# A change to a kernel

A Trainium2 kernel in Tile. Each change is traced through the code before it is run; then its result is given, and at the end why.

## The inputs

From the reference program:

~~~python
kernel_name = 'mk_gnn_resnorm_d2_gnn_r8_e5a633'
~~~

The reference program's inputs, by name, type and shape:

~~~text
x: float32 [6250, 256]
src: int32 [100000]
dst: int32 [100000]
L0_gnn_weight: float32 [512, 256]
L0_gnn_bias: float32 [256]
L1_gnn_W_gc: float32 [256, 256]
L1_gnn_b_gc: float32 [256]
L1_gnn_W_res: float32 [256, 256]
L1_gnn_b_res: float32 [256]
L1_gnn_Wg: float32 [256, 64]
L1_gnn_bg: float32 [64]
L1_gnn_w1: float32 [64, 256, 512]
L1_gnn_b1: float32 [64, 512]
L1_gnn_w2: float32 [64, 512, 256]
L1_gnn_b2: float32 [64, 256]
L1_gnn_gamma: float32 [256]
L1_gnn_beta: float32 [256]
~~~

## The kernel

This version passes the check below. Parts that the changes do not touch are left out, as marked.

~~~python
from contextlib import ExitStack
import concourse.bass as bass
import concourse.tile as tile
from concourse import mybir
from concourse.bass import ds
from concourse.masks import make_identity
from concourse._compat import with_exitstack
F32 = mybir.dt.float32
F16 = mybir.dt.float16
BF16 = mybir.dt.bfloat16
I32 = mybir.dt.int32
AF = mybir.ActivationFunctionType
OP = mybir.AluOpType
AX = mybir.AxisListType
PSUM = bass.MemoryType.PSUM
DRAM = bass.MemoryType.DRAM
P = 128
N = 6250
D = 256
E = 100000
# ... lines 21 to 24 left out
NT = (N + P - 1) // P
NCH = (E + P - 1) // P
ETAIL = E - (NCH - 1) * P
NPAD = NT * P
ACH, DCH = 200, 264
DENSE, EDGE, MORE = 448, 384, 368
ND = (EDGE + MORE + P - 1) // P
# ... lines 32 to 41 left out
OHB = 4
RBUF = (4, 6)
SECOND = {"x1": 2, "pT": 1, "t2": 2, "pB": 1, "pC": 1}
DX = D + NEXP
LAYER = {"xw": 3, "xb": 3, "po": 2, "o": 5, "rv": 2, "h3": 2}
# ... lines 47 to 50 left out
def edge_groups(c0, c1, width, most):
    groups = []
    while c0 < c1:
        g = 1
        while g < min(most, c1 - c0):
            e0, e1 = c0 * P, (c0 + g + 1) * P
            per = E * E / (2.0 * N * e1)
            if N * (e1 / E) ** 2 - N * (e0 / E) ** 2 + 1 + 5 * (e1 - e0) ** 0.5 / per > width:
                break
            g += 1
        groups.append((c0, g))
        c0 += g
# ... lines 63 to 69 stand in the diff
        e = c0 * P
        low.append(N * (e / E) ** 2 - 2.0 * N * e / E ** 2 * 5 * (e * (1 - e / E)) ** 0.5)
    last = []
    for t in range(NT):
        j = len(GGRP) - 1
        while j > 0 and low[j] >= (t + 1) * P:
            j -= 1
        last.append(j)
    need = [max([0] + [(t + 1) * P for t in range(NT) if last[t] < j]) for j in range(len(GGRP))]
    return last, need
TLAST, GNEED = tile_groups()
# ... lines 81 to 89 stand in the diff
            due = sorted((q for q in self.queue if q[0] <= self.now), key=lambda q: q[:2])
            if not due:
                return
            self.queue.remove(due[0])
            due[0][2]()
    def drain(self):
        while self.queue:
            self.advance()
class Track:
    def __init__(self, items, begin, end):
        self.items, self.n, self.done, self.begin, self.end = iter(items), len(items), 0, begin, end
    def at(self, step):
        due = self.n if step >= self.end else self.n * max(0, step + 1 - self.begin) // (self.end - self.begin)
        while self.done < due:
# ... lines 104 to 128 left out
):
    nc = tc.nc
    def inclusive_sums(pool, start, n, tag):
        cur, step = start, 1
        while step < n:
# ... lines 134 to 138 left out
    def ceil_div_p(pool, res, v, shape, tag):
        i = pool.tile(shape, I32, name=f"{tag}_i")
        nc.vector.tensor_scalar(i, v, float(P - 1), None, op0=OP.add)
# ... lines 142 to 164 left out
    gp = gpctx.enter_context(tc.tile_pool(name="gp", bufs=1, side="right"))
    acc = gp.tile([P, 2, NACC], F32, name="acc")
    deg = gp.tile([P, NT], F32, name="deg")
# ... lines 168 to 172 left out
    with ExitStack() as gctx:
# ... lines 174 to 180 left out
        ep1 = ep1ctx.enter_context(tc.tile_pool(name="ep1", bufs=1))
# ... lines 182 to 211 left out
        nothing = ep1.tile([P, 512], F32, name="nothing")
# ... lines 213 to 221 left out
        with tc.tile_pool(name="pl", bufs=1) as pl, tc.tile_pool(name="pps", bufs=1, space=PSUM) as pps:
# ... lines 223 to 241 left out
            first = pl.tile([P, NCH], F32, name="first")
            nc.vector.tensor_copy(first.rearrange("p (k c) -> p k c", k=2), pfirst[:, :, :half])
            base = pl.tile([P, NCH], F32, name="base")
            late = pl.tile([P, DCH], F32, name="late")
            groups = [(c0, c0, g) for c0, g in DGRP] + [(c0, c0, g) for c0, g in GGRP]
            runs = []
            for i, (c0, col, g) in enumerate(groups):
                if runs and runs[-1][3] == g and i not in (len(DGRP), 0):
                    runs[-1][4] += 1
                else:
                    runs.append([i, c0, col, g, 1])
            gbase = pl.tile([P, ng], F32, name="gbase")
            of_gathered = [r for r in runs if r[0] >= len(DGRP)]
            of_counted = [r for r in runs if r[0] < len(DGRP)]
# ... lines 256 to 265 left out
            nc.vector.tensor_sub(rel[:, DCH:], dst_f[:, DCH:], base[:, DCH:])
# ... lines 267 to 269 left out
            wins = slice(len(DGRP), ng)
            nc.vector.tensor_copy(base_i[:, wins], gbase[0:1, wins])
            nc.vector.tensor_scalar(wdst[:, wins], gbase[:, wins], iota_p, None, op0=OP.add)
# ... lines 273 to 276 left out
            nc.vector.memset(near[:, NG:], OUTSIDE)
            nc.vector.tensor_copy(near[:, :NG], rel[:, DCH:])
# ... lines 279 to 281 left out
            least = pl.tile([P, len(DGRP)], F32, name="least")
            for k, (a, b, lo_, hi_) in enumerate(((0, len(AGRP), 0, DENSE), (len(AGRP), len(DGRP), EDGE, EDGE + MORE))):
                v = least[:, a:b]
                nc.vector.tensor_scalar(v, gbase[:, a:b], float(-lo_), 0.0, op0=OP.add, op1=OP.max)
                nc.vector.tensor_scalar_min(v, v, float(hi_ - lo_ - DWIN))
                nc.vector.tensor_copy(base_i[:, a:b], least[0:1, a:b])
                nc.vector.scalar_tensor_tensor(v, v, float(lo_), gbase[:, a:b], op0=OP.add, op1=OP.not_equal)
            nc.vector.tensor_reduce(bad[:, 2:3], least, AX.X, OP.max)
            nc.vector.tensor_tensor(late, dst_f[:, :DCH], first[:, 1 : DCH + 1], op=OP.is_gt)
            nc.vector.tensor_reduce(bad[:, 3:4], late, AX.X, OP.max)
            nc.vector.tensor_sub(rel[:, :DCH], dst_f[:, :DCH], base[:, :DCH])
            out_w = pl.tile([P, NCH], F32, name="out_w")
            nc.vector.tensor_scalar(out_w[:, :DCH], rel[:, :DCH], float(DWIN), None, op0=OP.is_ge)
            nc.vector.tensor_scalar(out_w[:, DCH:], rel[:, DCH:], float(P), None, op0=OP.is_ge)
            nc.vector.scalar_tensor_tensor(out_w, rel, 0.0, out_w, op0=OP.is_lt, op1=OP.add)
            real = pl.tile([P, 1], F32, name="real")
            nc.vector.tensor_scalar(real, iota_p, float(ETAIL), None, op0=OP.is_lt)
            nc.vector.tensor_mul(out_w[:, NCH - 1 :], out_w[:, NCH - 1 :], real)
            nc.vector.tensor_reduce(bad[:, 0:1], out_w, AX.X, OP.max)
            nc.vector.tensor_tensor(need, gbase[:, len(DGRP) :], need, op=OP.is_lt)
            nc.vector.tensor_reduce(bad[:, 1:2], need, AX.X, OP.max)
            nc.vector.tensor_reduce(doubt, bad, AX.X, OP.max)
            hi_i = pl.tile([P, NCH], I32, name="hi_i")
            nc.vector.tensor_single_scalar(hi_i, src_i, 7, op=OP.arith_shift_right)
            nc.vector.memset(hi[:, NCH:], OUTSIDE)
            nc.vector.memset(lo[:, NCH:], 0.0)
            nc.vector.tensor_copy(hi[:, :NCH], hi_i)
            lo_i = pl.tile([P, NCH], I32, name="lo_i")
            nc.vector.tensor_single_scalar(lo_i, src_i, P - 1, op=OP.bitwise_and)
            nc.vector.tensor_copy(lo[:, :NCH], lo_i)
            nc.vector.scalar_tensor_tensor(rel[:, :DCH], hi_i[:, :DCH], float(DWIN), rel[:, :DCH],
                                           op0=OP.mult, op1=OP.add)
            nc.vector.tensor_scalar(real, real, -OUTSIDE, OUTSIDE, op0=OP.mult, op1=OP.add)
            nc.vector.tensor_add(hi[:, NCH - 1 : NCH], hi[:, NCH - 1 : NCH], real)
        cv = core.rearrange("(p r) d -> p r d", p=P)
        fills = [cv[:, r0 : r0 + 14, :] for r0 in range(0, 2 * NT, 14)]
        ordered = {mybir.EngineType.PE, mybir.EngineType.DVE, mybir.EngineType.Activation, mybir.EngineType.SP}
        trips = []
# ... lines 320 to 326 stand in the diff
                if turned is not None:
                    turned()
            def add():
# ... lines 330 to 337 stand in the diff
            return oh
        def dense_product(steps, psd, parts, side, windows):
            pd = {(h, w): psd.tile([P, b - a], F32, name=f"pd{h}{w}") for h in range(2) for w, (_, a, b, _) in enumerate(windows)}
            nxt = []
            def one(t, half):
                while half == 0 and len(nxt) < 3 and t + len(nxt) < NT:
                    nxt.append(parts(t + len(nxt)))
# ... lines 345 to 352 left out
            def add():
# ... lines 354 to 357 left out
            return [lambda t=t, k=k: one(t, k) for t in range(NT) for k in range(2)] + [lambda: steps.after(1, add)]
# ... lines 359 to 362 left out
        def any_order(table, counts):
            with ExitStack() as c:
                wk = c.enter_context(tc.tile_pool(name="wkx", bufs=2))
                ps = c.enter_context(tc.tile_pool(name="psx", bufs=2, space=PSUM))
                with tc.For_i(0, trips[0], 1) as ch:
# ... lines 368 to 385 left out
                    for w0_ in range(0, NPAD, P):
                        tw = wk.tile([P, 1], F32, name="tw")
                        nc.vector.tensor_scalar(tw, to, float(-w0_), None, op0=OP.add)
                        oh = wk.tile([P, P], F32, name="ohx")
                        nc.vector.tensor_scalar(oh, iota_row, tw, None, op0=OP.is_equal)
                        px = ps.tile([P, 2, P], F32, name="px")
# ... lines 392 to 395 left out
                        if counts:
                            pc = ps.tile([P, NT], F32, name="pc")
                            nc.tensor.matmul(pc[:, 0:1], oh, ones[:, 0:1], start=True, stop=True)
                            a = deg[:, w0_ // P : w0_ // P + 1]
                            nc.vector.tensor_add(a, a, pc[:, 0:1])
        xtv = x_t.rearrange("(k p) n -> p k n", p=P)
        x3v = x3_rows.rearrange("n s c -> n (s c)")
        h3v = h3_rows.rearrange("n h s c -> n (h s c)")
        def held(free, name):
# ... lines 405 to 411 stand in the diff
            yield 2
            yield from held(free, "xb")
# ... lines 414 to 419 stand in the diff
                nc.tensor.matmul(po, agg(k), w0[:, 2 + k, :], start=(k == 0), stop=(k == 1))
            yield 2
            if used is not None:
                used()
            yield from held(free, "o")
            o = wk.tile([P, D], F32, name="o", bufs=LAYER["o"])
            nc.vector.scalar_tensor_tensor(o, po, rdeg, xw, op0=OP.mult, op1=OP.add)
            free["xw"] += 1
            free["po"] += 1
# ... lines 429 to 436 left out
            nc.vector.reciprocal(ss, ss)
            nc.vector.scalar_tensor_tensor(o, o, ss, xb, op0=OP.mult, op1=OP.add)
            free["xb"] += 1
# ... lines 440 to 446 left out
            nc.vector.reciprocal(sd, sd)
# ... lines 448 to 450 left out
            nc.sync.dma_start(x1_rows[row, :], o)
            yield from held(free, "h3")
# ... lines 453 to 455 left out
            nc.scalar.activation(part[0], ov, AF.Copy, scale=rsq_out)
            yield 2
            yield from held(free, "rv")
            rv = wk.tile([P, 2, P], F32, name="rv", bufs=LAYER["rv"])
            nc.vector.scalar_tensor_tensor(rv, ov, rsq_out, part[0], op0=OP.mult, op1=OP.subtract)
            free["o"] += 1
            yield 1
            nc.scalar.copy(part[1], rv)
            yield 1
            nc.vector.tensor_sub(part[2], rv, part[1])
            free["rv"] += 1
            yield 1
            nc.sync.dma_start(h3v[row, :], h3.rearrange("p h s c -> p (h s c)"))
            free["h3"] += 1
        def staged(steps, gen):
            def go():
                wait = next(gen, None)
                if wait is not None:
                    steps.after(wait, go)
            go()
        with ExitStack() as c:
            wk = c.enter_context(tc.tile_pool(name="wkg", bufs=2))
            ps1 = c.enter_context(tc.tile_pool(name="ps1", bufs=1, space=PSUM))
            ps2 = c.enter_context(tc.tile_pool(name="ps2", bufs=2, space=PSUM))
            nbuf, xgrp = 9, 0
            while GGRP[xgrp][0] - DCH < FIRST:
                xgrp += 1
            xch = GGRP[xgrp][0]
            bufs = []
            rsq_out = wk.tile([P, NT], F32, name="rsq_out", bufs=1)
            rdegs = wk.tile([P, NT], F32, name="rdegs", bufs=1)
            ohp = None
            steps = Steps()
            complete = [-1]
            free = dict(LAYER)
            def edge_rows(pool, ch, dt):
                oh = pool.tile([P, P], dt, name="oh")
                r = rel[:, ch : ch + 1]
                if dt == F32 and ch % 2 and ch - DCH > 12:
                    nc.vector.tensor_scalar(oh, iota_row, r, None, op0=OP.is_equal)
                else:
                    nc.scalar.activation(oh, iota_row, AF.Abs, bias=r, scale=-1.0)
                    nc.scalar.activation(oh, oh, AF.Relu, bias=ones[:, 0:1], scale=-1.0)
# ... lines 499 to 504 stand in the diff
                    ohw = wk.tile([P, P], F32, name="ohw", bufs=2)
                    nc.vector.tensor_scalar(ohw, iota_row, wlo[:, j : j + 1], None, op0=OP.is_equal)
# ... lines 507 to 517 stand in the diff
                def more_rows(ch):
                    if ch >= NCH:
                        return
                    i = ch - DCH
                    if ch < xch:
                        ready.append(edge_rows(ohf, ch, F32))
                    else:
                        if i % OHB == 0 or near_now[0] is None:
                            near_now[0] = near4(ohp, i - i % OHB)
                        ready.append(near_now[0][:, :, i % OHB])
                near_now = [None]
                with tc.tile_pool(name="stf", bufs=1, side="right") as stf, \
                        tc.tile_pool(name="ohf", bufs=6, side="right") as ohf:
# ... lines 531 to 533 left out
                    for i in range(ahead):
                        more_rows(DCH + i)
                    for g_, (c0, g) in enumerate(GGRP[:xgrp]):
                        po = ps2.tile([P, D + 1], F32, name="po")
                        for ch in range(c0, c0 + g):
# ... lines 539 to 542 left out
                            nc.tensor.matmul(po, ready.pop(0), r, start=(ch == c0), stop=(ch == c0 + g - 1))
                            if ch == c0 + g - 1:
                                group_end(g_, po)
                            yield ch - DCH
                for i in range(ahead):
                    more_rows(xch + i)
                for g_, (c0, g) in enumerate(GGRP):
                    if g_ < xgrp:
                        continue
                    po = ps2.tile([P, D + 1], F32, name="po")
                    for ch in range(c0, c0 + g):
# ... lines 554 to 556 left out
                        oh = ready.pop(0)
                        for s in (2, 0, 1) if ch == c0 else (0, 1, 2):
                            w = D + (s == 2)
                            nc.tensor.matmul(po[:, :w], oh, r[:, s * D : s * D + w], start=(ch == c0 and s == 2),
                                             stop=(ch == c0 + g - 1 and s == 2))
                        if ch == c0 + g - 1:
                            group_end(g_, po)
                        yield ch - DCH
            def three(wx, t0):
# ... lines 566 to 572 left out
                nc.scalar.copy(x3[:, :n, 0, :], v)
# ... lines 574 to 576 left out
                nc.scalar.copy(x3[:, :n, 1, :], v)
# ... lines 578 to 581 left out
            def own(wx, psx, t):
                row = slice(t * P, (t + 1) * P)
                tt = wx.tile([P, 2, P], F32, name="tt")
                nc.sync.dma_start(tt, xtv[:, :, row])
                yield 4
                po = psx.tile([P, D], F32, name="px")
                for k in range(2):
                    nc.tensor.matmul(po, tt[:, k, :], w0[:, k, :], start=(k == 0), stop=(k == 1))
                yield 2
                xw = wx.tile([P, D], F32, name="xwo")
                nc.scalar.copy(xw, po)
                yield 2
                nc.sync.dma_start(xw_rows[row, :], xw)
# ... lines 595 to 608 left out
            def counts(ohc, psa):
                where = {}
                for j, (c0, g) in enumerate(DGRP):
# ... lines 612 to 614 left out
                def prepare(ch):
                    if ch >= DCH:
# ... lines 617 to 622 left out
                def add(j, pa):
# ... lines 624 to 628 left out
                    nc.scalar.copy(adj[:, :, ds(b + 1, DWIN - 1)], pa[:, :, 1:])
                def one(ch):
                    for k in range(0, 3) if ch == 0 else (2,):
                        prepare(ch + k)
                    j, first, last = where[ch]
# ... lines 634 to 636 left out
                    nc.tensor.matmul(pa[0].rearrange("p t w -> p (t w)"), low, places.pop(ch), start=first, stop=last)
                    by_source(low, high)
                    if last:
                        steps.after(2, lambda pa=pa[0]: add(j, pa))
                return [lambda ch=ch: one(ch) for ch in range(DCH)]
            def sources():
                made = {}
                def prepare(c0):
                    if c0 < NCH:
# ... lines 646 to 650 left out
                def one(c0):
                    for k in (0, 1) if c0 == DCH else (1,):
                        prepare(c0 + k * OHB)
                    ohs, ohh = made.pop(c0)
                    for k in range(min(OHB, NCH - c0)):
                        by_source(ohs[:, :, k], ohh[:, :, k])
                return [lambda c0=c0: one(c0) for c0 in range(DCH, NCH, OHB)]
            def by_destination(psg):
# ... lines 659 to 666 left out
                def add():
                    for w, (_, _, n, t) in enumerate(pieces):
                        a = deg[:n, t : t + 1]
                        nc.vector.tensor_add(a, a, pg[:n, w : w + 1])
                return [lambda w=w, t0=t0: some(w, t0, min(t0 + 7, NT)) for w in range(len(pieces))
                        for t0 in range(0, NT, 7)] + [lambda: steps.after(2, add)]
            def out_degrees(ph, psf):
# ... lines 674 to 680 left out
                nc.vector.tensor_scalar_min(doubt, pf, 1.0)
                for k, n in enumerate((NCH, NT)):
                    nc.vector.tensor_scalar(extra[:, k : k + 1], doubt[0:1, :], float(n), None, op0=OP.mult)
                nc.vector.tensor_scalar(sound, doubt, -1.0, 1.0, op0=OP.mult, op1=OP.add)
                nc.vector.tensor_scalar_max(rsq_out, hist, 1.0)
                nc.scalar.activation(rsq_out, rsq_out, AF.Sqrt)
# ... lines 687 to 698 stand in the diff
                cx, ca, cb, hold, cd, cg = (ExitStack() for _ in range(6))
                wx3 = cx.enter_context(tc.tile_pool(name="wx3", bufs=7))
                rows_of_g = gathered()
                next(rows_of_g)
                tracks = [Track([lambda t0=t0: staged(steps, three(wx3, t0)) for t0 in range(0, NT, 2)], 0, X_END)]
                size = 420
                tracks.append(Track([lambda v=v, a=a: nc.vector.memset(v[:, a : min(a + size, v.shape[1])], 0.0)
                                     for v, a0 in ((flat_a, by_pool), (flat_b, 0))
                                     for a in range(a0, v.shape[1], size)], 2, X_END + 4))
                due, wl, psl = 0.0, None, None
                psa, todo, dense_done = [None], list(range(ND, NT)) + list(range(ND)), 0
                def dense(end, adj, n, to):
# ... lines 711 to 716 left out
                    return Track(dense_product(steps, psd, parts, lambda x3, s, h: x3[:, s, h * P : (h + 1) * P],
                                               [(adj, 0, n, to)]), steps.now + 1, end)
                def work(i):
                    nonlocal due, wl, psl, ohp, dense_done
                    if i == X_END + 9:
                        cx.close()
                        st = c1.enter_context(tc.tile_pool(name="st", bufs=1))
                        for k in range(nbuf):
                            bufs.append(st.tile([P, 3 * D + 1], BF16, name=f"rows3{k}"))
# ... lines 726 to 730 left out
                        psx = ca.enter_context(tc.tile_pool(name="psx1", bufs=1, space=PSUM))
                        psa[0] = ca.enter_context(tc.tile_pool(name="psa", bufs=3, space=PSUM))
                        wx = ca.enter_context(tc.tile_pool(name="wx", bufs=3))
                        every = counts(ohc, psa)
                        tracks.append(Track(every[:ACH], i, A_END - 4))
                        tracks.append(Track(every[ACH:], A_END + 1, END - 4))
                        tracks.append(Track([lambda t=t: staged(steps, own(wx, psx, t)) for t in range(NT)],
                                            i + 4, A_END - 12))
                        tracks.append(Track(sources(), i + 8, END - 4))
                    if i == A_END:
                        ca.close()
                        psa[0] = cb.enter_context(tc.tile_pool(name="psb", bufs=2, space=PSUM))
                        tracks.append(dense(DA_END, adj_a, DENSE, 0))
                    if i == END:
                        cb.close()
                        with tc.tile_pool(name="psf", bufs=1, space=PSUM) as psf:
                            out_degrees(ph[0], psf)
                        hold.close()
                        wl = c1.enter_context(tc.tile_pool(name="wl", bufs=2))
                        psl = c1.enter_context(tc.tile_pool(name="psl", bufs=1, space=PSUM))
                        psg = cg.enter_context(tc.tile_pool(name="psg", bufs=1, space=PSUM))
                        tracks.append(Track(by_destination(psg), END + 4, DA_END))
                    for v in tracks:
                        v.at(i)
                    if i == DA_END + 3:
                        dense_done = DENSE // P
                        cd.close()
                        cg.close()
                        tracks.append(dense(DB_END, adj_b, MORE, EDGE))
                    if i == DB_END + 3:
                        dense_done = ND
# ... lines 762 to 771 stand in the diff
                while True:
                    work(i)
                    if i == END + 40:
                        for k, n in enumerate((NCH, NT)):
                            trips.append(nc.values_load(extra[0:1, k : k + 1], min_val=0, max_val=n))
                    if i < NG - 1:
                        next(rows_of_g)
                    elif not todo and not steps.queue:
# ... lines 780 to 785 left out
        nc.vector.tensor_scalar(deg, deg, sound, None, op0=OP.mult)
        any_order(x, True)
        nc.vector.tensor_scalar_max(rsq_in, deg, 1.0)
        nc.scalar.activation(rsq_in, rsq_in, AF.Sqrt)
        nc.vector.reciprocal(rsq_in, rsq_in)
        with ExitStack() as c:
            wk = c.enter_context(tc.tile_pool(name="wkr", bufs=1))
            ps = c.enter_context(tc.tile_pool(name="psr", bufs=1, space=PSUM))
            with tc.For_i(0, trips[1], 1) as t:
                agg = wk.tile([P, 2, P], F32, name="agg")
                nc.vector.tensor_copy(agg, acc[:, :, ds(t * P, P)])
                a = acc[:, :, ds(t * P, P)]
                nc.vector.tensor_sub(a, agg, agg)
                rdeg = wk.tile([P, 2], F32, name="rdeg")
                nc.vector.tensor_copy(rdeg[:, 0:1], deg[:, ds(t, 1)])
                nc.vector.tensor_copy(rdeg[:, 1:2], hist[:, ds(t, 1)])
                nc.vector.tensor_scalar_max(rdeg, rdeg, 1.0)
                nc.scalar.activation(rdeg[:, 1:2], rdeg[:, 1:2], AF.Sqrt)
                nc.vector.reciprocal(rdeg, rdeg)
                for _ in layer1(wk, ps, ds(t * P, P), lambda k: agg[:, k, :], rdeg[:, 0:1], rdeg[:, 1:2], dict(LAYER)):
                    pass
        ep1ctx.close()
        rt = gctx.enter_context(tc.tile_pool(name="rt", bufs=1))
# ... lines 809 to 818 left out
        for n, w in (("wres", L1_gnn_W_res), ("wgc", L1_gnn_W_gc)):
            wt = rt.tile([P, 2, DX], F32, name=n)
            nc.scalar.dma_start(wt[:, :, :D], w.rearrange("(k p) n -> p k n", p=P))
            wide.append(wt)
# ... lines 823 to 827 left out
        def widen(wk, ps):
            for w in wide:
                for k in range(2):
                    pn = ps.tile([P, 2, P], F32, name="pT")
# ... lines 832 to 835 left out
                    nc.scalar.copy(wt, pn)
                    yield 1
                    pc = ps.tile([P, NEXP], F32, name="pC")
# ... lines 839 to 841 left out
                    nc.scalar.copy(w[:, k, D:], pc)
# ... lines 843 to 849 left out
            pc = ps.tile([P, NEXP], F32, name="pC")
# ... lines 851 to 865 left out
        nc.vector.tensor_scalar(enum, iota_row[:, :NEXP], float(-NEXP), None, op0=OP.add)
# ... lines 867 to 873 left out
        tile_no = rt.tile([P, NT], F32, name="tile_no")
        nc.gpsimd.iota(tile_no, pattern=[[1, NT]], base=0, channel_multiplier=0,
                       allow_small_or_imprecise_dtypes=True)
        live = rt.tile([P, NT], F32, name="live")
        nc.vector.memset(live, 1.0)
        nc.vector.tensor_scalar(live[:, NT - 1 :], iota_p, float(rows(NT - 1)), None, op0=OP.is_lt)
        twice = rt.tile([P, 2], F32, name="twice")
        for s in range(2):
            nc.vector.tensor_scalar(twice[:, s : s + 1], iota_p, 2.0, float(s + 1), op0=OP.mult, op1=OP.add)
        def mixed(*lists):
            lists = [list(v) for v in lists]
            while any(lists):
# ... lines 886 to 892 stand in the diff
            nc.sync.dma_start(x1, x1_rows[row, :])
            yield 4
            yield from held(free, "pT")
            pn = ps.tile([P, 2, P], F32, name="pT")
            for k in range(2):
                nc.tensor.transpose(pn[:, k, :], x1[:, k * P : (k + 1) * P], ident)
            free["x1"] += 1
            yield 2
            yield from held(free, "t2")
            t2 = wk.tile([P, 2, P], F32, name="t2", bufs=SECOND["t2"])
            nc.scalar.copy(t2, pn)
            free["pT"] += 1
            yield 2
            yield from held(free, "pB")
            pr = pq.tile([P, DX], F32, name="pR")
# ... lines 908 to 913 stand in the diff
            free["t2"] += 1
            yield 2
            xl = wk.tile([P, DX], F32, name="xl")
            nc.scalar.activation(xl, pg, AF.Copy, scale=rsq)
            yield 1
            lg = xl[:, D:]
            sel = wk.tile([P, 2, NEXP], BF16, name="sel", bufs=3)
            at = wk.tile([P, 2], F32, name="at", bufs=3)
# ... lines 922 to 925 left out
            for s in range(2):
                first += [
                    lambda s=s: vec.tensor_reduce(top_t(s), lg, AX.X, OP.max),
                    lambda s=s: vec.scalar_tensor_tensor(tmp, lg, top_t(s), enum, op0=OP.is_equal, op1=OP.mult),
                    lambda s=s: vec.tensor_reduce(at[:, s : s + 1], tmp, AX.X, OP.min),
                    lambda s=s: vec.tensor_scalar(sel[:, s, :], enum, at[:, s : s + 1], None, op0=OP.is_equal)]
                if s == 0:
                    first.append(lambda: vec.scalar_tensor_tensor(lg, sel[:, 0, :], -1e30, lg, op0=OP.mult, op1=OP.add))
            if last is not None:
                first += [lambda s=s: vec.tensor_scalar(sel[:, s, :], sel[:, s, :], last, None, op0=OP.mult)
                          for s in range(2)]
            first += [lambda: vec.tensor_add(both, sel[:, 0, :], sel[:, 1, :]),
                      lambda: vec.tensor_scalar(place, at, float(CAP), float(NEXP * CAP + P), op0=OP.mult, op1=OP.add)]
            if last is not None:
                first.append(lambda: vec.tensor_scalar(place, place, last, None, op0=OP.mult))
            mixed(first, *([waiting.pop(0)] if waiting else []))
            free["pB"] += 1
            nc.sync.dma_start(xx_tok[row, :], xl[:, :D])
            yield 5
            yield from held(free, "pC")
            pc = ps.tile([P, NEXP], F32, name="pC")
# ... lines 947 to 950 left out
            slot = wk.tile([P, 2], F32, name="slot")
# ... lines 952 to 956 left out
            second = [
                lambda: vec.tensor_tensor(rank, sel, pc[:, None, :].to_broadcast([P, 2, NEXP]), op=OP.mult),
                lambda: vec.tensor_add(sofar, sofar, both),
                lambda: vec.tensor_reduce(slot, rank, AX.X, OP.add),
# ... lines 961 to 969 left out
            waiting.append(second)
            for _ in range(10 if last is None else 0):
                if second in waiting:
                    yield 1
            if second in waiting:
                waiting.remove(second)
                mixed(second)
            free["pC"] += 1
            yield 4
            rs = wk.tile([P, 2, 2, P], BF16, name="rs", bufs=3)
            for s in range(2):
                nc.scalar.activation(rs[:, s, 0, :], rw[:, s, :], AF.Copy, scale=twice[:, s : s + 1])
                nc.scalar.activation(rs[:, s, 1, :], rw[:, s, :], AF.Copy, scale=number)
            yield 3
            to_table([(rs[:, s, :, :], blk[:, s, :]) for s in range(2)])
        with ExitStack() as c:
            st = c.enter_context(tc.tile_pool(name="st2", bufs=1))
            ohg = c.enter_context(tc.tile_pool(name="ohg2", bufs=4))
# ... lines 988 to 990 left out
            nbuf, ng2 = 12, NCH - DCH
            bufs = [st.tile([P, 2, 3, P], BF16, name=f"rows3{i}") for i in range(nbuf)]
            steps = Steps()
            complete = [-1]
            free = dict(SECOND)
            def gathered3():
                ready = [near4(ohg, 0), near4(ohg, OHB)]
                for g_, (c0, g) in enumerate(GGRP):
                    po = both_po[:, g_ % 2, :, :]
                    for ch in range(c0, c0 + g):
                        i = ch - DCH
                        r = bufs[ch % nbuf]
                        gather_rows(r.rearrange("p h s c -> p (h s c)"), h3v, src_i[:, ch : ch + 1])
                        if i % OHB == 0 and i + 2 * OHB < ng2:
                            ready.append(near4(ohg, i + 2 * OHB))
                        oh = ready[0][:, :, i % OHB]
                        if i % OHB == OHB - 1:
                            ready.pop(0)
                        for s in range(3):
                            nc.tensor.matmul(po, oh, r[:, :, s, :], start=(ch == c0 and s == 0),
# ... lines 1011 to 1020 stand in the diff
                nc.sync.dma_start(x3, h3_rows[t * P : (t + 1) * P])
                return x3
            D2_END = 116
            T_GAP = (ng2 - D2_END - 12) / NT
            with tc.manual_schedule(engines=ordered), ExitStack() as c2:
                cd = ExitStack()
                psd = cd.enter_context(tc.tile_pool(name="psd2", bufs=1, space=PSUM))
                dense = Track(dense_product(steps, psd, parts3, lambda x3, s, h: x3[:, h, s, :],
                                            [(adj_a, 0, DENSE, 0), (adj_b, 0, MORE, EDGE)]), 2, D2_END)
                staged(steps, widen(wk, ps1))
                made, waiting, pw = [], [], []
                def to_table(pairs):
                    for rw, blk in pairs:
                        for i in range(2):
                            nc.tensor.matmul(pw[i], rw[:, i, :], blk, start=not made, stop=(len(made) == 2 * NT - 1))
                        made.append(rw)
                rows_of_g = gathered3()
                i, t, due = 0, 0, 0.0
                while i < ng2 or len(made) < 2 * NT or steps.queue:
                    if i < ng2:
                        next(rows_of_g)
                    dense.at(i)
                    if i == D2_END + 3:
                        cd.close()
# ... lines 1045 to 1059 stand in the diff
                        nc.sync.dma_start(v, zero[:, None, :].to_broadcast([P, v.shape[1], D]))
                    i += 1
                for _ in rows_of_g:
                    pass
                assert not fills
                for k in range(2):
# ... lines 1066 to 1069 left out
        with ExitStack() as c:
            wk = c.enter_context(tc.tile_pool(name="wkr2", bufs=1))
            ps = c.enter_context(tc.tile_pool(name="psr2", bufs=1, space=PSUM))
            with tc.For_i(0, trips[1], 1) as t:
                agg = wk.tile([P, 2, P], F32, name="agg")
                nc.vector.tensor_copy(agg, acc[:, :, ds(t * P, P)])
                col = wk.tile([P, 4], F32, name="col")
                for k, v in enumerate((rsq_in, live, tile_no)):
                    nc.vector.tensor_copy(col[:, k : k + 1], v[:, ds(t, 1)])
                best = wk.tile([P, 2], F32, name="best")
                def add_table(pairs):
                    pw = [ps.tile([P, NBLK], F32, name=f"pw{i}") for i in range(2)]
# ... lines 1082 to 1086 left out
                for _ in layer2(wk, ps, ps, ds(t * P, P), lambda k: agg[:, k, :], col[:, 0:1], lambda s: best[:, s : s + 1],
# ... lines 1088 to 1095 left out
    give = route.tile([P, NBLK + 2], I32, name="give")
# ... lines 1097 to 1100 left out
    with ExitStack() as c:
        rp = c.enter_context(tc.tile_pool(name="rp", bufs=1))
        wk = c.enter_context(tc.tile_pool(name="wkr", bufs=3))
        ps = c.enter_context(tc.tile_pool(name="psr", bufs=1, space=PSUM))
# ... lines 1105 to 1109 left out
        nc.vector.tensor_scalar(gate1, ex, 1.0, None, op0=OP.add)
        nc.vector.reciprocal(gate1, gate1)
# ... lines 1112 to 1114 left out
        ptot = ps.tile([P, NEXP], F32, name="ptot")
# ... lines 1116 to 1125 left out
        nc.vector.scalar_tensor_tensor(units[:, 1, :], units[:, 0, :], -2.0, nblk, op0=OP.mult, op1=OP.add)
# ... lines 1127 to 1131 left out
        for k in range(2):
            nc.vector.scalar_tensor_tensor(place[:, k, :], iota_row[:, :NEXP], float(BPE), place[:, k, :],
                                           op0=OP.mult, op1=OP.add)
        for k, done in enumerate((WSTATIC, NSTATIC)):
            nc.vector.tensor_scalar(more[:, k : k + 1], upto[k][0:1, NEXP - 1 : NEXP], float(-done), 0.0,
                                    op0=OP.add, op1=OP.max)
# ... lines 1138 to 1208 left out
    def unit(k, wk, ps, w1t, w2t, b2b, ix, xb, bias):
        nh = 2 - k
        pt = ps.tile([P, 2, 2, P], F32, name="pt")
# ... lines 1212 to 1241 left out
        for h in range(nh):
            po = ps.tile([P, D], F32, name="po")
# ... lines 1244 to 1252 left out
    with ExitStack() as c:
        wp = c.enter_context(tc.tile_pool(name="wp", bufs=4))
        gk = c.enter_context(tc.tile_pool(name="gkm", bufs=1))
        wk = c.enter_context(tc.tile_pool(name="wkm", bufs=3))
        ps = c.enter_context(tc.tile_pool(name="psm", bufs=2, space=PSUM))
# ... lines 1258 to 1293 left out
    with ExitStack() as c:
        fp = c.enter_context(tc.tile_pool(name="fp", bufs=1))
        wk = c.enter_context(tc.tile_pool(name="wkf", bufs=6))
# ... lines 1297 to 1317 left out
        with tc.manual_schedule(engines=ordered):
            with tc.tile_pool(name="pacc", bufs=1, space=PSUM) as pacc, tc.tile_pool(name="pd", bufs=3, space=PSUM) as pd:
# ... lines 1320 to 1363 left out
            with tc.tile_pool(name="pz", bufs=8, space=PSUM) as pz:
# ... lines 1365 to 1405 left out
                np_, lag, ahead = len(pairs), 2, 6
# ... lines 1407 to 1428 left out
def kernel(**inputs):
# ... lines 1430 to 1442 left out
    for name, v in laid:
        a = _np.ascontiguousarray(v)
        arrays[f"in_{name}_dram"] = a
        args.append(nc.dram_tensor(f"in_{name}_dram", a.shape, _mybir.dt.from_np(a.dtype), kind="ExternalInput").ap())
    for i, (shape, dtype) in enumerate(_OUTS):
        dt = _mybir.dt.from_np(_np.dtype(dtype))
        args.append(nc.dram_tensor(f"out_{i}_dram", shape, dt, kind="ExternalOutput").ap())
# ... lines 1450 to 1454 left out
~~~

## The check

Each version is built for the chip and then run in the instruction-level simulator with its race detector on. The run must end, and the outputs must be finite and agree with the reference within bounds. A version can fail by a data race, a semaphore race, a deadlock, NaN or inf, wrong values, a read of memory that it has not written, or a refusal by the build. The simulator fills memory that was never written with NaN and refuses most reads of bytes that still belong to an earlier tile. Tile gives a tile its slot at its first write; tiles of one tag take their slots in the order in which the code first writes them, while other ready work may be reordered; a deadlock over slots is found when the kernel is built.

## Change 1, to the kernel above

~~~diff
--- before.py
+++ after.py
@@ -63,7 +63,8 @@
     return groups
 AGRP = edge_groups(0, ACH, DWIN, DMAXG)
 DGRP = AGRP + edge_groups(ACH, DCH, DWIN, DMAXG)
-GGRP = edge_groups(DCH, NCH, P, 16)
+FINE = 24
+GGRP = edge_groups(DCH, NCH - FINE, P, 16) + edge_groups(NCH - FINE, NCH, P, 4)
 def tile_groups():
     low = []
     for c0, _ in GGRP:
@@ -81,9 +82,10 @@
 NG = NCH - DCH
 class Steps:
     def __init__(self):
-        self.now, self.queue = 0, []
+        self.now, self.queue, self.n = 0, [], 0
     def after(self, steps, fn):
-        self.queue.append((self.now + steps, len(self.queue), fn))
+        self.n += 1
+        self.queue.append((self.now + steps, self.n, fn))
     def advance(self):
         self.now += 1
         while True:
@@ -320,7 +322,7 @@
         def gather_rows(r, table, index):
             nc.gpsimd.indirect_dma_start(out=r, out_offset=None, in_=table,
                                          in_offset=bass.IndirectOffsetOnAxis(ap=index, axis=0))
-        def group_sums(steps, sums, pt, j, turned=None):
+        def group_sums(steps, sums, pt, j, turned=None, lag=(3, 5)):
             def turn():
                 for h in range(2):
                     nc.tensor.transpose(pt[:, h, :], sums[:, h * P : (h + 1) * P], ident)
@@ -330,8 +332,8 @@
                 b = nc.vector.value_load(base_i[0:1, j : j + 1], min_val=0, max_val=N - 1)
                 a = acc[:, :, ds(b, P)]
                 nc.vector.tensor_add(a, a, pt)
-            steps.after(3, turn)
-            steps.after(5, add)
+            steps.after(lag[0], turn)
+            steps.after(lag[1], add)
         def near4(pool, c0):
             oh = pool.tile([P, P, OHB], BF16, name="oh4")
             nc.vector.tensor_tensor(oh, iota_lo, near[:, None, c0 : c0 + OHB].to_broadcast([P, P, OHB]), op=OP.is_equal)
@@ -405,7 +407,7 @@
             while not free[name]:
                 yield 1
             free[name] -= 1
-        def layer1(wk, ps, row, agg, rdeg, rsq_out, free, used=None):
+        def layer1(wk, ps, row, agg, rdeg, rsq_out, free, used=None, ready=None, begin=None):
             yield from held(free, "xw")
             xw = wk.tile([P, D], F32, name="xw", bufs=LAYER["xw"])
             nc.sync.dma_start(xw, xw_rows[row, :])
@@ -414,6 +416,10 @@
             xb = wk.tile([P, D], F32, name="xb", bufs=LAYER["xb"])
             nc.sync.dma_start(xb, x[row, :])
             yield 2
+            while ready is not None and not ready():
+                yield 1
+            if begin is not None:
+                begin()
             yield from held(free, "po")
             po = ps.tile([P, D], F32, name="po1", bufs=LAYER["po"])
             for k in range(2):
@@ -499,6 +505,7 @@
                 return oh
             def group_end(g_, po):
                 j = len(DGRP) + g_
+                lag = (1, 1, 3, 5, 5, 6) if GGRP[g_][0] + GGRP[g_][1] < NCH - FINE else (0,) * 6
                 sums = wk.tile([P, D + 1], F32, name="sums")
                 pt = ps1.tile([P, 3, P], F32, name="pt")
                 def turned():
@@ -507,11 +514,16 @@
                     ohn = wk.tile([P, NT], F32, name="ohn", bufs=2)
                     nc.vector.tensor_scalar(ohn, iota_row[:, :NT], whi[:, j : j + 1], sums[:, D:],
                                             op0=OP.is_equal, op1=OP.mult)
-                    steps.after(1, lambda: nc.tensor.matmul(pt[:, 2, :NT], ohw, ohn, start=True, stop=True))
-                steps.after(1, lambda: nc.scalar.copy(sums, po))
-                group_sums(steps, sums, pt[:, :2, :], j, turned)
-                steps.after(5, lambda: nc.vector.tensor_add(deg, deg, pt[:, 2, :NT]))
-                steps.after(6, lambda: complete.__setitem__(0, g_))
+                    def count():
+                        nc.tensor.matmul(pt[:, 2, :NT], ohw, ohn, start=True, stop=True)
+                    if lag[0]:
+                        steps.after(lag[0], count)
+                    else:
+                        count()
+                steps.after(lag[1], lambda: nc.scalar.copy(sums, po))
+                group_sums(steps, sums, pt[:, :2, :], j, turned, lag[2:4])
+                steps.after(lag[4], lambda: nc.vector.tensor_add(deg, deg, pt[:, 2, :NT]))
+                steps.after(lag[5], lambda: complete.__setitem__(0, g_))
             def gathered():
                 ahead = 4
                 ready = []
@@ -687,12 +699,18 @@
                 nc.vector.reciprocal(rsq_out, rsq_out)
             def first_layer(t, wl, psl):
                 rdeg = rdegs[:, t : t + 1]
-                nc.vector.tensor_scalar_max(rdeg, deg[:, t : t + 1], 1.0)
-                nc.vector.reciprocal(rdeg, rdeg)
                 row = slice(t * P, (t + 1) * P)
+                turn = passed[1]
+                passed[1] += 1
+                def begin():
+                    passed[0] += 1
+                    nc.vector.tensor_scalar_max(rdeg, deg[:, t : t + 1], 1.0)
+                    nc.vector.reciprocal(rdeg, rdeg)
                 staged(steps, layer1(wl, psl, row, lambda k: acc[:, k, row], rdeg, rsq_out[:, t : t + 1], free,
                                      lambda: nc.scalar.copy(acc[:, :, row],
-                                                            nothing[:, : 2 * P].rearrange("p (h c) -> p h c", h=2))))
+                                                            nothing[:, : 2 * P].rearrange("p (h c) -> p h c", h=2)),
+                                     lambda: TLAST[t] <= complete[0] and passed[0] == turn, begin))
+            passed = [0, 0]
             X_END, A_END, END = 44, 262, 320
             DA_END, DB_END, B_GAP = 386, 476, 3.8
             with tc.manual_schedule(engines=ordered), ExitStack() as c1:
@@ -762,10 +780,10 @@
                         cd.close()
                     if i > END + 2 and i >= due:
                         for t in todo:
-                            if TLAST[t] <= complete[0] and (t >= ND or t < dense_done):
+                            if TLAST[t] <= complete[0] + 1 and (t >= ND or t < dense_done):
                                 first_layer(t, wl, psl)
                                 todo.remove(t)
-                                due = max(due, i - 2) + B_GAP
+                                due = max(due, i - 2) + (B_GAP if i < NG - 8 else 1)
                                 break
                     steps.advance()
                 i = 0
@@ -886,7 +904,7 @@
                 for v in lists:
                     if v:
                         v.pop(0)()
-        def layer2(wk, ps, pq, row, agg, rsq, top_t, last, number, free, waiting, to_table):
+        def layer2(wk, ps, pq, row, agg, rsq, top_t, last, number, free, waiting, to_table, ready=None):
             vec = nc.vector
             yield from held(free, "x1")
             x1 = wk.tile([P, D], F32, name="x1", bufs=SECOND["x1"])
@@ -908,6 +926,8 @@
             for k in range(2):
                 nc.tensor.matmul(pr, t2[:, k, :], wres[:, k, :], start=(k == 0), stop=False)
             nc.tensor.matmul(pr, full_bf[:3, :], bias3, start=False, stop=True)
+            while ready is not None and not ready():
+                yield 1
             pg = pq.tile([P, DX], F32, name="pG")
             for k in range(2):
                 nc.tensor.matmul(pg, agg(k), wgc[:, k, :], start=(k == 0), stop=(k == 1))
@@ -1011,10 +1031,11 @@
                                              stop=(ch == c0 + g - 1 and s == 2))
                         if ch == c0 + g - 1:
                             sums = wk.tile([P, D], F32, name="sums")
-                            steps.after(1, lambda po=po, sums=sums: nc.scalar.copy(sums, po.rearrange("p h c -> p (h c)")))
+                            lag = (1, 3, 5, 6) if c0 + g < NCH - FINE else (0, 0, 0, 0)
+                            steps.after(lag[0], lambda po=po, sums=sums: nc.scalar.copy(sums, po.rearrange("p h c -> p (h c)")))
                             pt = ps1.tile([P, 2, P], F32, name="pt")
-                            group_sums(steps, sums, pt, len(DGRP) + g_)
-                            steps.after(6, lambda g_=g_: complete.__setitem__(0, g_))
+                            group_sums(steps, sums, pt, len(DGRP) + g_, None, lag[1:3])
+                            steps.after(lag[3], lambda g_=g_: complete.__setitem__(0, g_))
                         yield i
             def parts3(t):
                 x3 = wk.tile([P, 2, 3, P], BF16, name="x3", bufs=5)
@@ -1045,15 +1066,16 @@
                         psq = c2.enter_context(tc.tile_pool(name="psq", bufs=1, space=PSUM))
                         psw = c2.enter_context(tc.tile_pool(name="psw", bufs=1, space=PSUM))
                         pw += [psw.tile([P, NBLK], F32, name=f"pw{k}") for k in range(2)]
-                    if i > D2_END + 3 and i >= due and t < NT and TLAST[t] <= complete[0]:
+                    if i > D2_END + 3 and i >= due and t < NT and TLAST[t] <= complete[0] + 1:
                         row = slice(t * P, (t + 1) * P)
                         end = t == NT - 1
                         staged(steps, layer2(
                             wk, ps1, psq, row, lambda k, row=row: acc[:, k, row], rsq_in[:, t : t + 1],
                             lambda s, t=t: top[:, s, t : t + 1], live[:, t : t + 1] if end else None,
-                            tile_no[:, t : t + 1], free, waiting, to_table))
+                            tile_no[:, t : t + 1], free, waiting, to_table,
+                            lambda t=t: TLAST[t] <= complete[0]))
                         t += 1
-                        due = max(due, i - 4) + T_GAP
+                        due = max(due, i - 4) + (T_GAP if i < ng2 - 16 else 2)
                     steps.advance()
                     if i % 40 == 20 and fills:
                         v = fills.pop(0)
~~~

### Trace

1. The hunks, in order.
- H1: `FINE = 24`; `GGRP` is split at chunk `NCH - FINE`, with at most 4 chunks per group after it. Feeds `TLAST`, `GNEED`, `gbase`, `base_i`.
- H2: the `Steps` tie-break key becomes a running counter `self.n`.
- H3, H4: `group_sums` takes `lag` for `turn` (writes PSUM `pt`) and `add` (reads `pt`, writes `acc`).
- H5, H6: `layer1` gains `ready` and `begin` between the `xb` load and `held(free, "po")`.
- H7, H8: `group_end` uses all-zero lags for late groups. Touches `sums`, `po`, `pt[:, :2]`, `pt[:, 2]`, `deg`, `complete`.
- H9: the `rdeg` computation moves into `begin`; `passed` is a ticket pair.
- H10: first-layer tiles launch one group early, with a shorter gap at the end.
- H11, H12: `layer2` gains a `ready` wait between the `pr` and `pg` matmuls; pool `psq`, counter `pB`.
- H13: zero lags in `gathered3`.
- H14: second-layer tiles launch one group early, gap 2 after `ng2 - 16`.

2. Numbers. NCH = ceil(100000/128) = 782, NG = 518, NT = 49, NCH − FINE = 758. At the tail the width per chunk is about 2·N·128/E = 16 nodes; four chunks give 64 + 1 + 5·√512/8 ≈ 79 ≤ 128. So there are six fine groups of 4 chunks: 758, 762, … 778, ending at i = 497, 501, … 517. Narrower groups only ease the `is_ge P` window check. The group ending at chunk 758 has `c0 + g = 758`, not `< 758`, so it takes zero lags too; it ends at i = 493. Growth is a few columns per `ng`-wide tile; the allocations are left out.

3. H2. Does the new key alter existing order? The old key was the queue length at insertion; the new one is strict insertion order. In `group_end`, `group_sums` queues `add` (5) before the `deg` add (5), and these touch different parts of `pt`. `count` at 3+1 precedes the `deg` add at 5 by time alone. The `layer1` and `layer2` generators share `held` counters for the tags in `LAYER` and `SECOND`, so there the slot counts do not hang on the tie-break.

4. Zero lags within one group. `group_end` runs inside `next(rows_of_g)`, after `work(i)` has called `steps.advance()`. All five items get time `now` and run in the next `advance`, sorted by counter: copy `sums ← po`, `turn`, `add`, `deg` add, `complete`. `turn` calls `turned()`, which with `lag[0] == 0` calls `count()` at once, so the matmul into `pt[:, 2, :NT]` is traced before `tensor_add(deg, deg, pt[:, 2, :NT])`. Had it been queued, its counter would have fallen after the `deg` add; the `else: count()` line closes that. Each write is traced before its read, so Tile draws the read-after-write waits.

5. Does `count` with `start=True` harm the transposes in the same bank? `pt` is 3·128·4 = 1536 bytes, one bank. The Trainium skill, PSUM — Partial Sum Buffer, states that a first matmul clears written-bits, not data; nothing accumulates onto `pt[:, :2]`, so the data stand. The same page warns of two engines in one bank: the PE writes and DVE reads of `pt` are within one tile, which Tile serialises.

6. Overlap at the boundary: can a zero-lag group overtake the lagged group before it, on the single `pt` slot (`ps1`, bufs=1) and on `complete`? Let the lagged group end at step s. Its `pt` reads are traced at s+5 and `complete` at s+6. The next group ends g steps later and acts at s+g+1. With g = 4 the times tie at s+5 with older items first, but `complete` would fall back for a moment; with g ≤ 3 the `pt` slot would cycle. So g of the group ending at 758 decides. Iterating `edge_groups` from 264, with width ≈ 0.01024(c1²−c0²) + 1 + 0.00905·c1·√g ≤ 128: groups of 16 to 328; 15 to 358; 14 to 386; 13 to 412; 12 to 448; 11 to 481; 10 to 531; 9 up to about 585; 8 up to about 649 or 657; 7 up to 747 (733+7: 105.6+1+17.7 = 124.3; 740+7: 106.6+1+17.9 = 125.5). From 747: 7 chunks give 107.6+1+18.1 = 126.7, reaching 754, which leaves g = 4. The close call is 585: 9 chunks give 108.7+1+16.1 = 125.8, so 594; 9 more give 110.3+17.4 = 127.7, so 603. Redone: 8 chunks at 603…651 (651+8: 107.3+1+16.9 = 125.2), 659 (126.7) to 667, then 667+8: 109.9+1+17.3 = 128.2 fails. Sevens from 667: 667 + 13·7 = 758, the last 751+7: 108.2+1+18.15 = 127.3. This corrects the earlier 747: the boundary group has g = 7 and acts at s+8, after s+6. Fine groups are 4 steps apart with one-step lifetimes.

7. H6, H9, H10: early launch. A tile needing group `complete+1` loads `xw` and `xb`, neither dependent on `acc`, then spins until `TLAST[t] <= complete[0] and passed[0] == turn`. `begin` reads `deg[:, t]` only then, and writes `rdeg` before `scalar_tensor_tensor(o, po, rdeg, xw)`. The matmul read of `acc` and the clearing `used()` follow. `passed` is defined before `first_layer` is first called. Can the spin last for ever? A waiter holds `xw` and `xb` (3 each). An earlier ticket could starve only if later tiles take all three slots. Launches are at least one step apart; spinners already standing on one `held` requeue each step in counter order, so they keep their order among themselves. A fresh launch in `work` runs before `advance`, when a slot freed in the last `advance` may be unclaimed, so one later tile can jump ahead; starvation needs three jumps with no release between, and the printed gap of 3.8 until i = 510 leaves few launches for it. The last group's `complete` is queued at step 516, before the exit test on `steps.queue`. The fallback call passes `ready=None`.

8. Slot order in manual mode. Waiting tiles only hold slots already counted by `held`; `po1` is taken after `begin`, so a waiter holds no PSUM bank.

9. H12, H14. The wait sits after `held(free, "pB")`, with `pR` written and `t2` held. `pB` = 1, so one tile waits there; `complete` advances by `rows_of_g` and `steps.advance()` regardless. `pg` reads `acc[:, k, row]` only after `ready`; the dense add precedes by `i > D2_END + 3`. `rsq_in` was final before this phase. Tile order: `held` guards the `x1`, `pT`, `t2`, `pB` and `pC` stages; `pT` = 1 and `pB` = 1 funnel the tiles. The `last` tile clears its own `second` at once, and `waiting.pop(0)` takes older ones first. With gap 2, `xl`, `sel` (bufs 3) and `slot` are throttled by `pB` and `pC`: `pC` is freed only once the tile's `second` is traced. `both_po` halves alternate by `g_ % 2` and are copied one step after the group ends. In H13 the items run in the same iteration's `advance`; the boundary case is step 6's, 7 > 6. The `sofar` matmul lines and the pool `wk` depth are left out.

10. Weighing. No printed line yields a certain fault. The riskiest new access is the early tile's read of `acc` and `deg`, closed by the `ready` lambdas `TLAST[t] <= complete[0]`; the next is the zero-lag `deg` add, closed by `else: count()`. The residual risk is a slot deadlock from tighter pacing or a trace-time spin. The forecast is a pass.

Verdict before the run: it passes the check (chance of passing: 70 in 100).

### Result

The version passed the check.

## Why change 1 passed

A near version deadlocked:

~~~text
DeadlockException: Deadlock detected!
Tile pt_13376 (needed by I-13433, InstMatmult from kernel.py::328) is waiting for a slot of tag 'pt' (without tag= or offset=, a tile's tag is its name) of pool 'ps1' (bufs=1); all of that tag's slots are held by pt_13415.
If the tiles on a line above must be live at the same time, raise bufs= for their tag or give some of them another tag.
  line 1467, in kernel: with _tile.TileContext(nc) as tc:
~~~

From that version to this one:

~~~diff
--- before.py
+++ after.py
@@ -506,5 +506,5 @@
             def group_end(g_, po):
                 j = len(DGRP) + g_
-                lag = (1, 1, 3, 5, 5, 6) if GGRP[g_][0] + GGRP[g_][1] < NCH - FINE else (0, 0, 0, 0, 2, 2)
+                lag = (1, 1, 3, 5, 5, 6) if GGRP[g_][0] + GGRP[g_][1] < NCH - FINE else (0,) * 6
                 sums = wk.tile([P, D + 1], F32, name="sums")
                 pt = ps1.tile([P, 3, P], F32, name="pt")
@@ -515,5 +515,10 @@
                     nc.vector.tensor_scalar(ohn, iota_row[:, :NT], whi[:, j : j + 1], sums[:, D:],
                                             op0=OP.is_equal, op1=OP.mult)
-                    steps.after(lag[0], lambda: nc.tensor.matmul(pt[:, 2, :NT], ohw, ohn, start=True, stop=True))
+                    def count():
+                        nc.tensor.matmul(pt[:, 2, :NT], ohw, ohn, start=True, stop=True)
+                    if lag[0]:
+                        steps.after(lag[0], count)
+                    else:
+                        count()
                 steps.after(lag[1], lambda: nc.scalar.copy(sums, po))
                 group_sums(steps, sums, pt[:, :2, :], j, turned, lag[2:4])
@@ -1027,5 +1032,5 @@
                         if ch == c0 + g - 1:
                             sums = wk.tile([P, D], F32, name="sums")
-                            lag = (1, 3, 5, 6) if c0 + g < NCH - FINE else (0, 0, 0, 1)
+                            lag = (1, 3, 5, 6) if c0 + g < NCH - FINE else (0, 0, 0, 0)
                             steps.after(lag[0], lambda po=po, sums=sums: nc.scalar.copy(sums, po.rearrange("p h c -> p (h c)")))
                             pt = ps1.tile([P, 2, P], F32, name="pt")
~~~

The weak place is the seam at `NCH - FINE`. Recounted, `edge_groups` ends its first part with 749–756 (lagged) and 756–758 (2 chunks, zero lags). If the first ends at step s, the second's items carry time s+2 and run in the advance to s+3, ahead of the first's `turn`. The later `pt` is written first and takes the one slot.

The rule comes from the code and the message: under `manual_schedule` PE keeps traced order, so that tile must finish before the older `turn`. `(0,) * 6` with `else: count()` traces its `turn`, `count`, `add` and `deg` add all before it.

In the near version `steps.after(lag[0], …)` queued the count matmul at s+3 with a newer counter, behind the older `turn`, and the `deg` add came at s+4. The older transposes waited for the slot, while the holder's matmul stood behind them on PE. This fits the message: I-13433 needs pt_13376, and the later pt_13415 holds the slot; line 328 is the transpose in `turn`, and by the queue order the first phase's seam is the only place where a later `pt` is written first and still has a PE write traced behind the older `turn`. The build gave no program. The third hunk moves only `complete` in `gathered3` and touches no `pt`. None of the three hunks was run alone.

One hazard remains: `complete` names the later group at s+3, before the older group's adds at s+5. The values agreed within the bounds.

On a chip. No chip run of this version is shown, and a pass in the simulator leaves that open.

The trace in hindsight. The outcome was reached by a wrong cause at the seam: the trace held that no group overtakes. Step 4 (`else: count()`) found the deciding line, but only for the `deg` order.

Step 6: "groups of 16 to 328" is false; 328+16 gives 123.6, so they run to 344. "The boundary group has g = 7" is false; sevens run from 672 to 756, leaving g = 2. "With g ≤ 3 the `pt` slot would cycle" is false; g = 2 builds. "With g = 4 the times tie at s+5 with older items first" is false too: the newer items carry time s+4 and sort ahead of the older adds at s+5. Step 9's "7 > 6" falls likewise. Step 10's "closed by the `ready` lambdas" misses `complete` running ahead from s+3 to s+5.

Step 7's starvation argument was a guess, and step 9 rested on left-out lines; the pass settles both for this build.

To carry over. When consecutive groups get different trace lags on a bufs=1 tile under `manual_schedule`, compute the group size at the seam exactly and list the queue order there: an overtaking tile must have no access left that the engines' traced order puts behind the older tile's first write or behind work that waits for it, and a progress marker like `complete` must not let a tile pass `ready` before the older group's adds.
